# A change to a kernel

A Trainium2 kernel in raw Bass. Each change is traced through the code before it is run; then its result is given, and at the end why.

## The inputs

From the reference program:

~~~python
kernel_name = 'mk_prb_d1_jaxref_r8_406f87'
_drawn_inputs = setup_inputs
def setup_inputs(seed: int=0):
    np.random.seed(seed)
    _w = jnp.asarray
    def _L0_attn_setup():
        import jax, jax.numpy as jnp
        import numpy as np
        D_MODEL = 128
        H = 16
        BZ = 64
        key = jax.random.key(seed)
        ks = jax.random.split(key, 9)
        B, N = (4, 512)
        s = 1.0 / np.sqrt(D_MODEL)
        x = jax.random.normal(ks[0], (B, N, D_MODEL), jnp.float32)
        Wq = jax.random.normal(ks[1], (D_MODEL, D_MODEL), jnp.float32) * s
        Wk = jax.random.normal(ks[2], (D_MODEL, D_MODEL), jnp.float32) * s
        Wv = jax.random.normal(ks[3], (D_MODEL, D_MODEL), jnp.float32) * s
        Wo = jax.random.normal(ks[4], (D_MODEL, D_MODEL), jnp.float32) * s
        bq = jax.random.normal(ks[5], (D_MODEL,), jnp.float32) * 0.01
        bk = jax.random.normal(ks[6], (D_MODEL,), jnp.float32) * 0.01
        bv = jax.random.normal(ks[7], (D_MODEL,), jnp.float32) * 0.01
        bo = jax.random.normal(ks[8], (D_MODEL,), jnp.float32) * 0.01
        return {'x': x, 'Wq': Wq, 'bq': bq, 'Wk': Wk, 'bk': bk, 'Wv': Wv, 'bv': bv, 'Wo': Wo, 'bo': bo}
    _L0_attn_in = _L0_attn_setup()
    def _L0_ffn_setup():
        import jax, jax.numpy as jnp
        import numpy as np
        BS, L, D = (4, 256, 128)
        H, E, K = (8, 16, 2)
        HD = D // H
        I = 512 // H
        key = jax.random.key(seed)
        ks = jax.random.split(key, 10)
        s = lambda k, shp, fan: jax.random.normal(k, shp, jnp.float32) / np.sqrt(fan)
        return {'x': jax.random.normal(ks[0], (BS, L, D), jnp.float32), 'Wm': s(ks[1], (D, D), D), 'bm': jnp.zeros((D,), jnp.float32), 'expert_emb': jax.random.normal(ks[2], (HD, E), jnp.float32), 'W1': s(ks[3], (E, HD, I), HD), 'b1': jnp.zeros((E, I), jnp.float32), 'W2': s(ks[4], (E, I, HD), I), 'b2': jnp.zeros((E, HD), jnp.float32), 'Wo': s(ks[5], (D, D), D), 'bo': jnp.zeros((D,), jnp.float32)}
    _L0_ffn_in = _L0_ffn_setup()
    _d = {'L0_attn_x': _L0_attn_in['x'], 'L0_attn_Wq': _L0_attn_in['Wq'], 'L0_attn_bq': _L0_attn_in['bq'], 'L0_attn_Wk': _L0_attn_in['Wk'], 'L0_attn_bk': _L0_attn_in['bk'], 'L0_attn_Wv': _L0_attn_in['Wv'], 'L0_attn_bv': _L0_attn_in['bv'], 'L0_attn_Wo': _L0_attn_in['Wo'], 'L0_attn_bo': _L0_attn_in['bo'], 'L0_ffn_Wm': _L0_ffn_in['Wm'], 'L0_ffn_bm': _L0_ffn_in['bm'], 'L0_ffn_expert_emb': _L0_ffn_in['expert_emb'], 'L0_ffn_W1': _L0_ffn_in['W1'], 'L0_ffn_b1': _L0_ffn_in['b1'], 'L0_ffn_W2': _L0_ffn_in['W2'], 'L0_ffn_b2': _L0_ffn_in['b2'], 'L0_ffn_Wo': _L0_ffn_in['Wo'], 'L0_ffn_bo': _L0_ffn_in['bo']}
    _x0 = _d['L0_attn_x']
    _d['L0_attn_x'] = jax.random.normal(jax.random.fold_in(jax.random.key(seed), 1), (16, 512, 128), dtype=_x0.dtype)
    del _x0
    return _d
def setup_inputs(seed=0):
    import zlib
    import numpy as np
    out = dict(_drawn_inputs(seed))
    spreads = {'L0_ffn_bm': (0.0, 0.1),
     'L0_ffn_b1': (0.0, 0.1),
     'L0_ffn_b2': (0.0, 0.1),
     'L0_ffn_bo': (0.0, 0.1)}
    factors = {'L0_attn_bq': 38.231, 'L0_attn_bk': 64.0, 'L0_attn_bv': 5.843, 'L0_attn_bo': 6.164}
    for name, (base, spread) in spreads.items():
        noise = np.random.default_rng([zlib.crc32(name.encode()), seed]).standard_normal(out[name].shape)
        drawn = base * np.exp(spread * noise) if base else spread * noise
        out[name] = jnp.asarray(drawn.astype(out[name].dtype))
    for name, factor in factors.items():
        out[name] = (out[name] * factor).astype(out[name].dtype)
    return out
~~~

## The kernel

This version passes the check below. Parts that the changes do not touch are left out, as marked.

~~~python
from contextlib import ExitStack
import concourse.bass as bass
from concourse import mybir
F32 = mybir.dt.float32
BF16 = mybir.dt.bfloat16
U32 = mybir.dt.uint32
ALU = mybir.AluOpType
ACT = mybir.ActivationFunctionType
AX = mybir.AxisListType
B, N, D = 16, 512, 128
P = 128
NT = N // P
AH, AD = 16, 8
NG = AH // 2
BZ = 64
NBK = N // BZ
FH, FD = 8, 16
NE, HID = 16, 64
NTILE = NE * HID // P
# ... lines 20 to 25 stand in the diff
GATE_ROWS = 3 * NE
BIG = 3.0e38
HEAD_ORDER = [0, 2, 4, 6, 1, 3, 5, 7]
GROUPS = FH * NTILE // 2
G_RING = 8
UNITS = [[(0, 0), (1, 128), (7, 320), (2, 512), (3, 768)], [(4, 0), (5, 256), (6, 512)]]
UNIT_WIDTH = [1024, 768]
PAIR_WIDTH = sum(UNIT_WIDTH)
def query_runs(m):
    if m < 3:
        return [(0, BZ * (m + 2))]
    last = min(m + 1, NBK - 1)
    return [(0, BZ), (BZ * (m - 1), BZ * (last - m + 2))]
def key_range(i):
    if i == 0:
        return 0, N
# ... lines 42 to 52 stand in the diff
    def up(self, k=1):
        self.n += k
        return self.base + self.n
    @property
    def now(self):
        return self.base + self.n
def over_batches(eng, counts, prologue, body):
    prologue()
    before = [c.n for c in counts]
    body(0, True)
    per = [c.n - k for c, k in zip(counts, before)]
    with eng.Fori(1, B - 1, 1) as b:
        for c, k, p in zip(counts, before, per):
            c.base, c.n = b * p + k, 0
        body(b, True)
    for c, k, p in zip(counts, before, per):
        c.base, c.n = (B - 1) * p + k, 0
    body(B - 1, False)
def wait(eng, sem, value):
    if not (isinstance(value, int) and value <= 0):
        eng.wait_ge(sem, value)
def program(nc, x, wq, bq, wk, bk, wv, bv, wo_a, wm, bm, emb, w1b1, w2, b2, wo_f, bo_a, bo_f,
            ident_d, gate_spread_d, head_sum_d, den_spread_d, rank_d, minus_d, zero_d, out):
    with ExitStack() as ctx:
        def sb(name, shape, dt=F32):
            return ctx.enter_context(nc.sbuf_tensor(name, shape, dt))
        def ps(name, shape):
            return ctx.enter_context(nc.psum_tensor(name, shape, F32))
        def sem(name):
            return ctx.enter_context(nc.semaphore(name))
# ... lines 83 to 88 stand in the diff
        emb_sb = sb("emb", [P, P])
# ... lines 90 to 96 stand in the diff
            "p (c n) -> p c n", c=3)
        w1_st = sb("w1_st", [FFN_ROWS + 3, NE * HID], BF16)
        w2_sb = sb("w2", [P, NTILE, 32])
        b2_sb = sb("b2", [P, P])
        ident = sb("ident", [P, P])
        gate_spread = sb("gate_spread", [P, 4, P], BF16)
        head_sum = sb("head_sum", [P, 2, 32])
        den_spread = sb("den_spread", [P, P])
# ... lines 105 to 114 left out
        xnT = sb("xnT", [P, N])
        q32, k32, t32, gT32 = (sb(n, [P, N]) for n in ("q32", "k32", "t32", "gT32"))
# ... lines 117 to 120 left out
        z, pz, c1, one1, z2, one2 = (sb(n, rt) for n in ("z", "pz", "c1", "one1", "z2", "one2"))
# ... lines 122 to 124 left out
        q_st = sb("q_st", [P, NG, N], BF16)
        k_dg = sb("k_dg", [P, 2, NG, N], BF16)
        v_dg = sb("v_dg", [P, NBK, NG, 32])
        gates = sb("gates", [P, 2, N])
        mx = sb("mx", [P, P])
        mT32, m_tmp = sb("mT32", [NG * NBK, P]), sb("m_tmp", [NG * NBK, P])
        m_parts = sb("m_parts", [NG * NBK, 3, P], BF16)
        combT = sb("combT", [P, N])
        o_sb = sb("o_sb", [P, 2, N])
        rden = sb("rden", [P, 2, N])
        o_nrm = sb("o_nrm", [P, 2, N])
        xr = sb("xr", [P, NT, D])
        xb = sb("xb", [P, NT, D])
        y = sb("y", [P, NT, D])
        ring = ps("ring", [P, 2, 2, N])
        u_bank, g_bank, s_bank, c_bank = (ps(n, [P, N]) for n in ("u_bank", "g_bank", "s_bank", "c_bank"))
        const_in = sem("const_in")
        made = sem("made")
        w1_split = sem("w1_split")
# ... lines 144 to 147 left out
        t_split, g_split, m_split = sem("t_split"), sem("g_split"), sem("m_split")
        t_in, g_in, qk_in, m_in = sem("t_in"), sem("g_in"), sem("qk_in"), sem("m_in")
        pz_ready = sem("pz_ready")
        gate_ready = sem("gate_ready")
        v_ready = sem("v_ready")
        ring_full, ring_free = sem("ring_full"), sem("ring_free")
        u_full, u_free = sem("u_full"), sem("u_free")
        g_full, g_free = sem("g_full"), sem("g_free")
        s_full, s_free = sem("s_full"), sem("s_free")
# ... lines 157 to 162 stand in the diff
        out_rows = out.rearrange("(b t p) d -> b p t d", p=P, t=NT)
        loads = [
            (wm_sb[:, :], wm), (ident[:, :], ident_d), (wq_sb[:, :], wq), (wk_sb[:, :], wk),
            (bias3[:, 0:1], bq), (bias3[:, 1:2], bk), (bias3[:, 2:3], bm), (emb_sb[:, :], emb),
            (w1raw[:, :], w1b1), (rank[:, :], rank_d.broadcast_to([P, NT * FH * NE])),
# ... lines 168 to 170 left out
            (wof_sb[:, :], wo_f), (woa_sb[:, :, :], wo_a),
            (bo_two[:, 0, :], bo_a.broadcast_to([P, D])), (bo_two[:, 1, :], bo_f.broadcast_to([P, D])),
        ]
        N_MADE = 7
# ... lines 175 to 184 stand in the diff
                sp.dma_start(xt[:, :, :], x_rows[b]).then_inc(x_in, 16)
            def restack_ffn():
                sp.wait_ge(t_split, t_s.up())
                for s, (part, _) in enumerate(TERMS):
                    sp.dma_start(t_st[FD * s:FD * (s + 1), :, :], t_parts[:, part, :]).then_inc(t_in, 16)
                sp.wait_ge(g_split, g_s.up())
                for ab in range(2):
                    for part in range(3):
                        r = HALF * ab + NE * part
                        sp.dma_start(g_st[r:r + NE, :, :],
                                     g_parts[HALF * ab:HALF * (ab + 1), part, :]).then_inc(g_in, 16)
            def restack_qk():
# ... lines 197 to 201 left out
                for ab in range(2):
                    for s, (part, _) in enumerate(TERMS):
                        r = HALF * ab + AD * s
                        sp.dma_start(q_st[r:r + AD, :, :],
                                     q_parts[HALF * ab:HALF * (ab + 1), part, :]).then_inc(qk_in, 16)
                sp.wait_ge(k_split, k_s.up())
                for ab in range(2):
                    for s, (_, part) in enumerate(TERMS):
# ... lines 210 to 217 stand in the diff
                sp.wait_ge(made, N_MADE)
                for ab in range(2):
                    r = HALF * ab + QK_ROWS
                    sp.dma_start(k_dg[r:r + 3, ab, :, :], minus_d).then_inc(w1_in, 16)
                sp.wait_ge(w1_split, 1)
                for s, (_, part) in enumerate(TERMS):
                    sp.dma_start(w1_st[FD * s:FD * (s + 1), :], w1parts[0:FD, part, :]).then_inc(w1_in, 16)
                for part in range(3):
# ... lines 226 to 256 stand in the diff
            def power():
                pool.wait_ge(var_ready, var_s.up())
                nc.gpsimd.tensor_tensor(rstd[:, :], var_eps[:, :], minus_half[:, :], ALU.pow).then_inc(rstd_ready, 1)
            zeros = zero_col[:, :].broadcast_to([P, N])
            def split(src, parts, done):
                link(nc.gpsimd.tensor_tensor(parts[:, 0, :], src, zeros, ALU.add))
# ... lines 263 to 275 stand in the diff
                nc.gpsimd.memset(zero_col[:, :], 0.0).then_inc(made, 1)
                nc.gpsimd.memset(minus_half[:, :], -0.5).then_inc(made, 1)
                nc.gpsimd.memset(q_st[:, :, :].bitcast(U32), 0).then_inc(made, 1)
                nc.gpsimd.memset(k_dg[:, :, :, :].bitcast(U32), 0).then_inc(made, 1)
                pool.wait_ge(const_in, 16 * len(loads))
                pool.wait_ge(made, N_MADE)
# ... lines 282 to 325 stand in the diff
            x_s, r_s, sf, cf, uf, gf, pz_s = (Count() for _ in range(7))
            m_s, t_s, g_s, t_in_s, g_in_s, m_in_s, xb_s, y_s, comb_s, v_s, o_s = (Count() for _ in range(11))
            counts = [step, x_s, r_s, sf, cf, uf, gf, pz_s, m_s, t_s, g_s, t_in_s, g_in_s, m_in_s, xb_s, y_s,
# ... lines 329 to 332 left out
            def split(src, parts, tmp, done):
                link(nc.vector.tensor_copy(parts[:, 0, :], src))
                link(nc.vector.tensor_tensor(tmp, src, parts[:, 0, :], ALU.subtract))
                link(nc.vector.tensor_copy(parts[:, 1, :], tmp))
                nc.vector.tensor_tensor(parts[:, 2, :], tmp, parts[:, 1, :], ALU.subtract).then_inc(done, 1)
            def norm_stats():
# ... lines 339 to 346 left out
                nc.vector.tensor_scalar(var_eps[:, :], mean_var[:, :, 1], EPS, None, ALU.add).then_inc(var_ready, 1)
            def normalise():
                dve.wait_ge(rstd_ready, r_s.up())
                for j in range(NT):
# ... lines 351 to 359 stand in the diff
                dve.wait_ge(c_free, cf.now)
                wait(dve, t_in, t_in_s.now)
# ... lines 362 to 373 stand in the diff
            def per_head(k, spread=True):
                v = top[:, k, :].rearrange("p (r h) -> p r h", h=4)
                return v.unsqueeze(3).broadcast_to([P, R, 4, NE]) if spread else v
            def route():
                dve.wait_ge(s_full, sf.up())
# ... lines 379 to 392 left out
                link(nc.vector.tensor_tensor(c1[:, :], one1[:, :], one2[:, :], ALU.add))
                dve.wait_ge(pz_ready, pz_s.up())
                link(nc.vector.tensor_reduce(per_head(4, False), by_expert(pz), AX.X, ALU.add))
                link(nc.vector.reciprocal(top[:, 5, :], top[:, 4, :]))
# ... lines 397 to 405 stand in the diff
                dve.wait_ge(g_split, g_s.up())
            def take_v():
                dve.wait_ge(s_full, sf.up())
                for m in range(NBK):
                    for ab in range(2):
                        rows = slice(HALF * ab, HALF * (ab + 1))
                        src = s_bank[rows, m * HALF:(m + 1) * HALF].rearrange("p (g d) -> p g d", d=AD)
                        bias = bv_sb[rows, HALF * ab:HALF * (ab + 1)].rearrange("p (g d) -> p g d", d=AD)
# ... lines 414 to 426 stand in the diff
                nc.vector.tensor_copy(mT32[:, :], s_bank[rows, 0:P]).then_inc(s_free, 1)
                dve.wait_ge(s_free, sf.now)
                wait(dve, m_in, m_in_s.now)
                m_in_s.up(16 * 6)
# ... lines 431 to 461 stand in the diff
                nc.vector.memset(v_dg[:, :, :, :], 0.0).then_inc(made, 1)
                nc.vector.memset(mx[:, :], 0.0)
                dve.wait_ge(made, N_MADE)
                for ab in range(2):
                    rows = slice(HALF * ab, HALF * (ab + 1))
                    ins = nc.vector.memset(v_dg[rows, :, :, 16 * ab + AD:16 * ab + AD + 1], 1.0)
# ... lines 468 to 512 stand in the diff
            mm = nc.tensor.matmul
            xn_s, s_uses, c_uses, u_uses, g_uses, ring_uses = (Count() for _ in range(6))
            gate_s, hid_s, prob_s, gated_s, t_in_s, g_in_s, qk_s, m_s, o_s, on_s, y_s = (Count() for _ in range(11))
            counts = [xn_s, s_uses, c_uses, u_uses, g_uses, ring_uses, gate_s, hid_s, prob_s, gated_s, t_in_s, g_in_s,
                      qk_s, m_s, o_s, on_s, y_s]
            def claim(free, uses):
                wait(pe, free, uses.now)
                uses.up()
            def turn_xn():
# ... lines 522 to 525 left out
                ins.then_inc(s_full, 1)
            def project(weight, bank, free, uses, full):
                claim(free, uses)
                mm(bank[:, :], weight[:, :], xnT[:, :], start=True, stop=True).then_inc(full, 1)
            def project_t():
# ... lines 531 to 547 stand in the diff
                    for ab in range(2):
                        ins = mm(s_bank[HALF * ab:HALF * (ab + 1), m * HALF:(m + 1) * HALF],
# ... lines 550 to 567 stand in the diff
                    ins = mm(ring[:, gi % 2, a, :], w1_st[:, t * P:(t + 1) * P], t_st[:, h, :], start=True, stop=True)
                ins.then_inc(ring_full, 1)
            def second(n):
                h, u = HEAD_ORDER[n // 2], n % 2
                claim(g_free, g_uses)
                mm(g_bank[:, :], gate_spread[0:HALF + GATE_ROWS, 2 * (h % 2) + u, :], g_st[0:HALF + GATE_ROWS, h // 2, :],
                   start=True, stop=True).then_inc(g_full, 1)
                claim(u_free, u_uses)
                pe.wait_ge(hid_ready, hid_s.now + 2 * (n + 1))
                for a in range(4):
                    t = 4 * u + a
# ... lines 579 to 593 stand in the diff
                        for ab in range(2):
                            ins = mm(ring[HALF * ab:HALF * (ab + 1), n, bank, c0:c0 + width],
                                     k_dg[:, ab, g, m * BZ:(m + 1) * BZ], q_st[:, g, lo:lo + width],
# ... lines 597 to 603 stand in the diff
                        n = next(k for k in range(2) if m in [a for a, _ in UNITS[k]])
                        col = dict(UNITS[n])[m] + n * UNIT_WIDTH[0]
# ... lines 606 to 673 stand in the diff
                        if g == 0:
                            pe.wait_ge(hid_ready, hid_s.now + n - 1)
                        else:
# ... lines 677 to 705 stand in the diff
    import numpy as _np
# ... lines 707 to 722 left out
        for ab in range(2):
# ... lines 724 to 731 left out
    for ab in range(2):
        for part in range(3):
            for e in range(NE):
                gate_spread[ab, NE * part + e, ab, e // 8, e % 8, :] = 1
    head_sum = _np.zeros((NE // 2, FD, 2, 2, FD), f32)
    for o in range(FD):
        for ab in range(2):
            head_sum[:, o, ab, ab, o] = 1
    den_spread = _np.zeros((8, 16, 8, 16), f32)
# ... lines 741 to 765 left out
~~~

## The check

Each version is built for the chip and then run in the instruction-level simulator with its race detector on. The run must end, and the outputs must be finite and agree with the reference within bounds. A version can fail by a data race, a semaphore race, a deadlock, NaN or inf, wrong values, a read of memory that it has not written, or a refusal by the build. The simulator fills memory that was never written with NaN and refuses most reads of bytes that still belong to an earlier tile.

## Change 1, to the kernel above

~~~diff
--- before.py
+++ after.py
@@ -20,6 +20,7 @@
 EPS = 1e-5
 SCALE = float(AD) ** -0.5
 TERMS = [(0, 0), (0, 1), (0, 2), (1, 0), (1, 1), (2, 0)]
+QK_DMAS = 2 + 4 * len(TERMS)
 QK_ROWS = len(TERMS) * AD
 HALF = 64
 FFN_ROWS = len(TERMS) * FD
@@ -42,11 +43,12 @@
     return BZ * (i - 1), BZ * min(i + 2, NBK)
 CHUNKS = [[(0, 0)], [(1, 0), (2, 192), (7, 384)], [(3, 0), (4, 192)], [(5, 0), (6, 192)]]
 REDUCES = [[(0, 0, 1, 512)], [(1, 0, 2, 192), (7, 384, 1, 128)], [(3, 0, 2, 192)], [(5, 0, 2, 192)]]
-FIRST_CHUNK_GROUP = 11
-C_PREP = 3
-C_USES = 1 + C_PREP + 2
-S_PREP = 3
-S_USES = 1 + 4 * NG + 1 + S_PREP + 1
+FIRST_CHUNK = 10
+MAX_AT = FIRST_CHUNK + 2 * NG + 1
+LAG = 5
+OUT_AT = 8
+PREP_S, PREP_C, OUT_S, OUT_C = 3, 3, 1, 2
+GELU_S, GELU_C = 2 * NG + 2, 2 * NG + 1
 class Count:
     def __init__(self):
         self.base, self.n = 0, 0
@@ -83,6 +85,7 @@
         wq_sb, wk_sb, wv_sb, wm_sb, wof_sb = (sb(n, [P, D]) for n in ("wq", "wk", "wv", "wm", "wof"))
         woa_sb = sb("woa", [P, 2, D])
         bias3 = sb("bias3", [P, 3])
+        bq_scaled = sb("bq_scaled", [P, 1])
         bv_sb = sb("bv", [P, D])
         bo_two = sb("bo_two", [P, 2, D])
         bo_sb = sb("bo", [P, D])
@@ -90,7 +93,8 @@
         arena = sb("arena", [P, 2 * G_RING * 2 * N])
         hid = arena[:, 0:G_RING * 2 * N].rearrange("p (r a n) -> p r a n", a=2, n=N)
         gated = arena[:, G_RING * 2 * N:].rearrange("p (h n) -> p h n", n=N)
-        prob = arena[:, 0:NG * PAIR_WIDTH].rearrange("p (g w) -> p g w", g=NG)
+        prob_half = [arena[:, h * G_RING * 2 * N:h * G_RING * 2 * N + 4 * PAIR_WIDTH].rearrange(
+            "p (g w) -> p g w", g=4) for h in range(2)]
         w1raw = arena[0:FD + 1, 0:NE * HID]
         w1tmp = arena[0:FD + 1, NE * HID:2 * NE * HID]
         w1parts = arena[0:FD + 1, 2 * NE * HID:4 * NE * HID].bitcast(BF16)[:, 0:3 * NE * HID].rearrange(
@@ -157,6 +161,7 @@
         c_full, c_free = sem("c_full"), sem("c_free")
         hid_ready, gated_ready, prob_ready = sem("hid_ready"), sem("gated_ready"), sem("prob_ready")
         comb_ready, o_ready, on_ready = sem("comb_ready"), sem("o_ready"), sem("on_ready")
+        gates_ready = sem("gates_ready")
         xb_ready, y_out = sem("xb_ready"), sem("y_out")
         dve_done, act_done, pool_done = sem("dve_done"), sem("act_done"), sem("pool_done")
         x_rows = x.rearrange("(b t p) d -> b p t d", p=P, t=NT)
@@ -175,10 +180,9 @@
         block = ctx.enter_context(nc.Block())
         @block.sync
         def _(sp):
-            x_used, xr_used, y_seen = Count(), Count(), Count()
+            x_used, xr_used, c_seen, ring_seen = Count(), Count(), Count(), Count()
             q_s, k_s, t_s, g_s, m_s = Count(), Count(), Count(), Count(), Count()
-            ring_seen = Count()
-            counts = [x_used, xr_used, y_seen, q_s, k_s, t_s, g_s, m_s, ring_seen]
+            counts = [x_used, xr_used, c_seen, ring_seen, q_s, k_s, t_s, g_s, m_s]
             def load_x(b):
                 wait(sp, xn_ready, x_used.now)
                 x_used.up()
@@ -210,8 +214,18 @@
                         r = HALF * ab + AD * s
                         sp.dma_start(k_dg[r:r + AD, ab, :, :],
                                      k_parts[HALF * ab:HALF * (ab + 1), part, :]).then_inc(qk_in, 16)
+            def place_max():
+                sp.wait_ge(m_split, m_s.up())
+                for ab in range(2):
+                    for part in range(3):
+                        r = HALF * ab + QK_ROWS + part
+                        sp.dma_start(q_st[r:r + 1, :, :],
+                                     m_parts[:, part, HALF * ab:HALF * (ab + 1)]).then_inc(m_in, 16)
+                ring_seen.up(GROUPS + 2 * NG)
+            def store(b):
+                sp.wait_ge(c_free, c_seen.up(OUT_C))
+                sp.dma_start(out_rows[b], y[:, :, :]).then_inc(y_out, 16)
             def prologue():
-                y_seen.up(S_PREP)
                 load_x(0)
                 for dst, src in loads:
                     sp.dma_start(dst, src).then_inc(const_in, 16)
@@ -226,31 +240,30 @@
                     r = FFN_ROWS + part
                     sp.dma_start(w1_st[r:r + 1, :], w1parts[FD:FD + 1, part, :]).then_inc(w1_in, 16)
                 restack_ffn()
+                restack_qk()
+                place_max()
+                c_seen.up(PREP_C + GELU_C)
             def body(b, more):
-                restack_qk()
+                if more:
+                    load_x(b + 1)
                 wait(sp, xb_ready, xr_used.now)
                 xr_used.up()
                 sp.dma_start(xr[:, :, :], x_rows[b]).then_inc(xr_in, 16)
                 if more:
-                    load_x(b + 1)
-                sp.wait_ge(m_split, m_s.up())
-                for ab in range(2):
-                    for part in range(3):
-                        r = HALF * ab + QK_ROWS + part
-                        sp.dma_start(q_st[r:r + 1, :, :],
-                                     m_parts[:, part, HALF * ab:HALF * (ab + 1)]).then_inc(m_in, 16)
-                ring_seen.up(GROUPS + 2 * NG)
+                    restack_ffn()
+                    restack_qk()
+                    c_seen.up(PREP_C)
+                store(b)
                 if more:
-                    restack_ffn()
-                sp.wait_ge(s_free, y_seen.up(S_USES if more else S_USES - S_PREP))
-                sp.dma_start(out_rows[b], y[:, :, :]).then_inc(y_out, 16)
+                    place_max()
+                    c_seen.up(GELU_C)
             over_batches(sp, counts, prologue, body)
             sp.wait_ge(y_out, 16 * B)
         @block.gpsimd
         def _(pool):
             step = Count()
-            var_s, q_s, k_s, xr_s, q_in_s, s_s, c_s = (Count() for _ in range(7))
-            counts = [step, var_s, q_s, k_s, xr_s, q_in_s, s_s, c_s]
+            var_s, q_s, k_s, xr_s, q_in_s, c_s = (Count() for _ in range(6))
+            counts = [step, var_s, q_s, k_s, xr_s, q_in_s, c_s]
             def link(ins):
                 ins.then_inc(pool_done, 1)
                 pool.wait_ge(pool_done, step.up())
@@ -263,13 +276,13 @@
                 link(nc.gpsimd.tensor_tensor(qk_tmp[:, :], src, parts[:, 0, :], ALU.subtract))
                 link(nc.gpsimd.tensor_tensor(parts[:, 1, :], qk_tmp[:, :], zeros, ALU.add))
                 nc.gpsimd.tensor_tensor(parts[:, 2, :], qk_tmp[:, :], parts[:, 1, :], ALU.subtract).then_inc(done, 1)
-            def split_qk(q_use, k_use):
+            def split_qk():
                 wait(pool, qk_in, q_in_s.now)
-                q_in_s.up(26 * 16)
-                pool.wait_ge(s_free, s_s.up(q_use))
+                q_in_s.up(QK_DMAS * 16)
+                pool.wait_ge(c_free, c_s.up(2))
                 split(q32[:, :], q_parts, q_split)
                 pool.wait_ge(q_split, q_s.up())
-                pool.wait_ge(c_free, c_s.up(k_use))
+                pool.wait_ge(c_free, c_s.up())
                 split(k32[:, :], k_parts, k_split)
                 pool.wait_ge(k_split, k_s.up())
             def prologue():
@@ -282,44 +295,87 @@
                 nc.gpsimd.tensor_tensor(bo_sb[:, :], bo_two[:, 0, :], bo_two[:, 1, :], ALU.add).then_inc(made, 1)
                 pool.wait_ge(made, N_MADE + 1)
                 power()
-                split_qk(S_PREP, C_PREP)
+                split_qk()
+                c_s.up(GELU_C)
             def body(b, more):
+                if more:
+                    power()
                 pool.wait_ge(xr_in, xr_s.up(16))
-                wait(pool, s_free, s_s.now)
+                pool.wait_ge(c_free, c_s.now)
                 for j in range(NT):
                     ins = nc.gpsimd.tensor_tensor(xb[:, j, :], xr[:, j, :], bo_sb[:, :], ALU.add)
                 ins.then_inc(xb_ready, 1)
                 if more:
-                    power()
-                    split_qk(S_USES - 1, C_USES - 2)
-                    s_s.up()
-                    c_s.up(2)
+                    split_qk()
+                    c_s.up(OUT_C + GELU_C)
             over_batches(pool, counts, prologue, body)
         @block.scalar
         def _(act):
-            ring_s, l2_s, z_s, xnT_s, used = Count(), Count(), Count(), Count(), Count()
-            counts = [ring_s, l2_s, z_s, xnT_s, used]
-            def gate_exp(use=S_PREP - 1, later=1):
-                act.wait_ge(s_free, z_s.up(use))
-                z_s.up(later)
+            ring_s, l2_s, g_s, s_s, c_s, o1_s = (Count() for _ in range(6))
+            counts = [ring_s, l2_s, g_s, s_s, c_s, o1_s]
+            def take_xnT():
+                act.wait_ge(s_full, s_s.up())
+                nc.scalar.activation(xnT[:, :], s_bank[:, :], ACT.Identity).then_inc(s_free, 1)
+            def gate_exp():
+                act.wait_ge(s_free, s_s.up())
                 nc.scalar.activation(pz[:, :], z[:, :], ACT.Exp).then_inc(pz_ready, 1)
+                s_s.up()
+            def take_q():
+                act.wait_ge(c_full, c_s.up(2))
+                nc.scalar.activation(q32[:, :], c_bank[:, :], ACT.Identity, bias=bq_scaled[:, :],
+                                     scale=SCALE).then_inc(c_free, 1)
+            def take_k():
+                act.wait_ge(c_full, c_s.up())
+                nc.scalar.activation(k32[:, :], c_bank[:, :], ACT.Identity, bias=bias3[:, 1:2]).then_inc(c_free, 1)
+            def copy_gates(n):
+                act.wait_ge(g_full, g_s.up())
+                if n >= 2:
+                    act.wait_ge(u_free, l2_s.now + n - 1)
+                nc.scalar.activation(gates[:, n % 2, :], g_bank[:, :], ACT.Identity).then_inc(g_free, 1)
+            def gelu_phase():
+                for gi in range(GROUPS + LAG):
+                    if gi < GROUPS:
+                        act.wait_ge(ring_full, ring_s.up())
+                        if gi >= G_RING and gi % 2 == 0:
+                            act.wait_ge(u_full, l2_s.now + (gi - G_RING) // 2 + 1)
+                        nc.scalar.activation(hid[:, gi % G_RING, :, :], ring[:, gi % 2, :, :],
+                                             ACT.Gelu).then_inc(hid_ready, 1)
+                    if gi >= LAG and (gi - LAG) % 2 == 0:
+                        copy_gates((gi - LAG) // 2)
+                l2_s.up(2 * FH)
+                s_s.up(GELU_S)
+                c_s.up(GELU_C)
+            def prologue():
+                act.wait_ge(const_in, 16 * len(loads))
+                nc.scalar.mul(bq_scaled[:, :], bias3[:, 0:1], SCALE).then_inc(act_done, 1)
+                act.wait_ge(act_done, 1)
+                take_xnT()
+                gate_exp()
+                take_q()
+                take_k()
+                gelu_phase()
             def body(b, more):
-                for gi in range(GROUPS):
-                    act.wait_ge(ring_full, ring_s.up())
-                    if gi % 2 == 0:
-                        wait(act, u_full, l2_s.now + (gi - G_RING) // 2 + 1 if gi >= G_RING else l2_s.now)
-                    nc.scalar.activation(hid[:, gi % G_RING, :, :], ring[:, gi % 2, :, :], ACT.Gelu).then_inc(hid_ready, 1)
-                    used.up()
-                l2_s.up(2 * FH + 1)
                 for g in range(NG):
                     for n in range(2):
                         act.wait_ge(ring_full, ring_s.up())
                         at = n * UNIT_WIDTH[0]
                         src = ring[:, n, :, :].rearrange("p a n -> p (a n)")[:, 0:UNIT_WIDTH[n]]
-                        nc.scalar.activation(prob[:, g, at:at + UNIT_WIDTH[n]], src, ACT.Exp).then_inc(prob_ready, 1)
-                    if more and g == 3:
-                        gate_exp(S_USES - 2, 2)
-            over_batches(act, counts, gate_exp, body)
+                        nc.scalar.activation(prob_half[g // 4][:, g % 4, at:at + UNIT_WIDTH[n]], src,
+                                             ACT.Exp).then_inc(prob_ready, 1)
+                    if more and g == 1:
+                        take_xnT()
+                    if more and g == 5:
+                        gate_exp()
+                    if more and g == 6:
+                        take_q()
+                if more:
+                    take_k()
+                    s_s.up(OUT_S)
+                    c_s.up(OUT_C)
+                    l2_s.up()
+                    g_s.up()
+                    gelu_phase()
+            over_batches(act, counts, prologue, body)
         @block.vector
         def _(dve):
             step = Count()
@@ -351,9 +407,6 @@
                     ins = nc.vector.tensor_scalar(xn[:, j, :], xt[:, j, :], mean_var[:, j, 0:1], rstd[:, j:j + 1],
                                                   ALU.subtract, ALU.mult)
                 ins.then_inc(xn_ready, 1)
-            def take_xnT():
-                dve.wait_ge(s_full, sf.up())
-                nc.vector.tensor_copy(xnT[:, :], s_bank[:, :]).then_inc(s_free, 1)
             def take_t():
                 dve.wait_ge(c_full, cf.up())
                 nc.vector.tensor_scalar(t32[:, :], c_bank[:, :], bias3[:, 2:3], None, ALU.add).then_inc(c_free, 1)
@@ -362,12 +415,6 @@
                 t_in_s.up(16 * len(TERMS))
                 split(t32[:, :], t_parts, dve_tmp[:, :], t_split)
                 dve.wait_ge(t_split, t_s.up())
-            def take_q():
-                dve.wait_ge(s_full, sf.up())
-                nc.vector.tensor_scalar(q32[:, :], s_bank[:, :], bias3[:, 0:1], SCALE, ALU.add, ALU.mult).then_inc(s_free, 1)
-            def take_k():
-                dve.wait_ge(c_full, cf.up())
-                nc.vector.tensor_scalar(k32[:, :], c_bank[:, :], bias3[:, 1:2], None, ALU.add).then_inc(c_free, 1)
             R = NT * FH // 4
             def by_expert(t):
                 return t[:, :].rearrange("p (r e h) -> p r h e", r=R, h=4)
@@ -397,9 +444,9 @@
                 link(nc.vector.tensor_tensor(z2[:, :], pz[:, :], c1[:, :], ALU.mult))
                 nc.vector.tensor_tensor(by_expert(c1), by_expert(z2), per_head(5), ALU.mult).then_inc(gate_ready, 1)
             def take_gates():
-                dve.wait_ge(c_full, cf.up())
-                nc.vector.tensor_copy(gT32[:, :], c_bank[:, :]).then_inc(c_free, 1)
-                dve.wait_ge(c_free, cf.now)
+                dve.wait_ge(s_full, sf.up())
+                nc.vector.tensor_copy(gT32[:, :], s_bank[:, :]).then_inc(s_free, 1)
+                dve.wait_ge(s_free, sf.now)
                 wait(dve, g_in, g_in_s.now)
                 g_in_s.up(16 * 6)
                 split(gT32[:, :], g_parts, dve_tmp[:, :], g_split)
@@ -414,13 +461,14 @@
                         ins = nc.vector.tensor_tensor(v_dg[rows, m, :, 16 * ab:16 * ab + AD], src, bias, ALU.add)
                 ins.then_inc(s_free, 1)
             def take_max(g, c):
-                dve.wait_ge(s_full, sf.up())
+                bank, full, free, cnt = ((s_bank, s_full, s_free, sf), (c_bank, c_full, c_free, cf))[c % 2]
+                dve.wait_ge(full, cnt.up())
                 for i, col, n, width in REDUCES[c]:
                     at = g * NBK + i
                     ins = nc.vector.tensor_reduce(mx[:, at:at + n],
-                                                  s_bank[:, col:col + n * width].rearrange("p (n w) -> p n w", n=n),
+                                                  bank[:, col:col + n * width].rearrange("p (n w) -> p n w", n=n),
                                                   AX.X, ALU.max)
-                ins.then_inc(s_free, 1)
+                ins.then_inc(free, 1)
             def take_mT():
                 rows = slice(0, NG * NBK)
                 dve.wait_ge(s_full, sf.up())
@@ -431,31 +479,52 @@
                 split(mT32[:, :], m_parts, m_tmp[:, :], m_split)
                 dve.wait_ge(m_split, m_s.up())
             def gate_half(n):
-                dve.wait_ge(g_full, gf.up())
-                nc.vector.tensor_copy(gates[:, n % 2, :], g_bank[:, :]).then_inc(g_free, 1)
-                dve.wait_ge(g_free, gf.now)
+                dve.wait_ge(g_free, gf.up())
                 dve.wait_ge(u_full, uf.up())
                 nc.vector.tensor_tensor(gated[:, n, :], u_bank[:, :], gates[:, n % 2, :], ALU.mult).then_inc(u_free, 1)
             def take_comb():
                 dve.wait_ge(c_full, cf.up())
                 nc.vector.tensor_copy(combT[:, :], c_bank[:, :]).then_inc(c_free, 1)
             def take_o(grp):
-                bank, full, free, cnt = ((u_bank, u_full, u_free, uf), (g_bank, g_full, g_free, gf))[grp]
-                dve.wait_ge(full, cnt.up())
+                bank, full, free = ((u_bank, u_full, u_free), (g_bank, g_full, g_free))[grp]
+                dve.wait_ge(full, uf.up() if grp == 0 else gf.now)
                 nc.vector.tensor_copy(o_sb[:, grp, :], bank[:, :]).then_inc(free, 1)
             def normalise_o(grp):
-                dve.wait_ge(c_full, cf.up())
-                nc.vector.reciprocal(rden[:, grp, :], c_bank[:, :]).then_inc(c_free, 1)
-                dve.wait_ge(c_free, cf.now)
+                bank, full, free, cnt = ((c_bank, c_full, c_free, cf), (s_bank, s_full, s_free, sf))[grp]
+                dve.wait_ge(full, cnt.up())
+                nc.vector.reciprocal(rden[:, grp, :], bank[:, :]).then_inc(free, 1)
+                dve.wait_ge(free, cnt.now)
                 nc.vector.tensor_tensor(o_nrm[:, grp, :], o_sb[:, grp, :], rden[:, grp, :], ALU.mult).then_inc(on_ready, 1)
             def finish():
                 dve.wait_ge(xb_ready, xb_s.up())
                 wait(dve, y_out, y_s.now)
                 y_s.up(16)
-                dve.wait_ge(s_full, sf.up())
-                ins = nc.vector.tensor_tensor(y[:, :, :].rearrange("p t d -> p (t d)"), s_bank[:, :],
-                                              xb[:, :, :].rearrange("p t d -> p (t d)"), ALU.add)
-                ins.then_inc(s_free, 1)
+                dve.wait_ge(c_full, cf.up())
+                nc.vector.tensor_tensor(y[:, :, :].rearrange("p t d -> p (t d)"), c_bank[:, :],
+                                        xb[:, :, :].rearrange("p t d -> p (t d)"), ALU.add).then_inc(c_free, 1)
+            def gelu_phase(with_out):
+                half = chunk = 0
+                for gi in range(GROUPS + LAG):
+                    if gi == 0:
+                        take_v()
+                        if with_out:
+                            take_o(1)
+                    if with_out and gi in (1, 2):
+                        normalise_o(gi - 1)
+                    if with_out and gi == OUT_AT:
+                        finish()
+                    if FIRST_CHUNK <= gi < FIRST_CHUNK + 2 * NG:
+                        take_max(chunk // 4, chunk % 4)
+                    if gi >= LAG and (gi - LAG) % 2 == 0:
+                        gate_half(half)
+                        half += 1
+                    if FIRST_CHUNK <= gi < FIRST_CHUNK + 2 * NG:
+                        take_max((chunk + 1) // 4, (chunk + 1) % 4)
+                        chunk += 2
+                    if gi == MAX_AT:
+                        take_mT()
+                assert half == 2 * FH and chunk == 4 * NG
+                take_comb()
             def prologue():
                 nc.vector.memset(t_st[:, :, :], 1.0).then_inc(made, 1)
                 nc.vector.memset(g_st[:, :, :].bitcast(U32), 0).then_inc(made, 1)
@@ -468,45 +537,35 @@
                 link(ins)
                 dve.wait_ge(const_in, 16 * len(loads))
                 norm_stats()
-                split(w1raw[:, :], w1parts, w1tmp[:, :], w1_split)
+                split(w1raw, w1parts, w1tmp, w1_split)
                 normalise()
-                take_xnT()
+                sf.up()
                 take_t()
                 route()
-                take_q()
+                cf.up()
                 take_gates()
-                take_k()
+                cf.up()
+                gelu_phase(False)
             def body(b, more):
-                half = 0
-                chunk = 0
-                take_v()
-                for gi in range(GROUPS + 3):
-                    while chunk < 4 * NG and gi < GROUPS and FIRST_CHUNK_GROUP + chunk // 2 <= gi:
-                        take_max(chunk // 4, chunk % 4)
-                        chunk += 1
-                    if gi >= 3 and gi % 2 == 1 or gi == GROUPS + 2:
-                        pass
-                    if gi % 2 == 1 and gi >= 3:
-                        gate_half(half)
-                        half += 1
-                    if gi == FIRST_CHUNK_GROUP + 2 * NG:
-                        take_mT()
-                assert half == 2 * FH
-                take_comb()
                 if more:
                     norm_stats()
                     normalise()
-                    take_xnT()
+                    sf.up()
                     take_t()
                     route()
-                    take_q()
+                    cf.up()
+                take_o(0)
+                if more:
                     take_gates()
-                    take_k()
-                take_o(0)
-                normalise_o(0)
-                take_o(1)
-                normalise_o(1)
-                finish()
+                    cf.up()
+                    gf.up()
+                    gelu_phase(True)
+                else:
+                    gf.up()
+                    take_o(1)
+                    normalise_o(0)
+                    normalise_o(1)
+                    finish()
             over_batches(dve, counts, prologue, body)
         @block.tensor
         def _(pe):
@@ -531,17 +590,17 @@
                 wait(pe, s_free, s_uses.now)
                 project(wm_sb, c_bank, c_free, c_uses, c_full)
             def logits():
-                wait(pe, c_free, c_uses.now)
+                pe.wait_ge(c_free, c_uses.now)
                 claim(s_free, s_uses)
                 for j in range(NT):
                     ins = mm(s_bank[:, j * P:(j + 1) * P], t32[:, j * P:(j + 1) * P], emb_sb[:, :], start=True, stop=True)
                 ins.then_inc(s_full, 1)
             def turn_gates():
                 pe.wait_ge(gate_ready, gate_s.up())
-                claim(c_free, c_uses)
+                claim(s_free, s_uses)
                 for j in range(NT):
-                    ins = nc.tensor.transpose(c_bank[:, j * P:(j + 1) * P], c1[:, j * P:(j + 1) * P], ident[:, :])
-                ins.then_inc(c_full, 1)
+                    ins = nc.tensor.transpose(s_bank[:, j * P:(j + 1) * P], c1[:, j * P:(j + 1) * P], ident[:, :])
+                ins.then_inc(s_full, 1)
             def values():
                 claim(s_free, s_uses)
                 for m in range(NBK):
@@ -550,18 +609,19 @@
                                  xnT[:, m * BZ:(m + 1) * BZ], wv_sb[:, HALF * ab:HALF * (ab + 1)], start=True, stop=True)
                 ins.then_inc(s_full, 1)
             def score_chunk(g, c):
-                claim(s_free, s_uses)
+                bank, full, free, uses = ((s_bank, s_full, s_free, s_uses), (c_bank, c_full, c_free, c_uses))[c % 2]
+                claim(free, uses)
                 for i, col in CHUNKS[c]:
                     lo, hi = key_range(i)
                     for ab in range(2):
-                        ins = mm(s_bank[HALF * ab:HALF * (ab + 1), col:col + hi - lo],
+                        ins = mm(bank[HALF * ab:HALF * (ab + 1), col:col + hi - lo],
                                  q_st[:, g, i * BZ:(i + 1) * BZ], k_dg[:, ab, g, lo:hi], start=True, stop=True)
-                ins.then_inc(s_full, 1)
+                ins.then_inc(full, 1)
             def turn_max():
+                pe.wait_ge(c_free, c_uses.now)
                 claim(s_free, s_uses)
                 nc.tensor.transpose(s_bank[:, 0:P], mx[:, :], ident[:, :]).then_inc(s_full, 1)
             def hidden(gi):
-                claim(ring_free, ring_uses) if False else None
                 h = HEAD_ORDER[gi // 4]
                 for a in range(2):
                     t = 2 * (gi % 4) + a
@@ -579,15 +639,18 @@
                     slot = (2 * n + a // 2) % G_RING
                     ins = mm(u_bank[32 * a:32 * (a + 1), :], w2_sb[:, t, :], hid[:, slot, a % 2, :], start=True, stop=True)
                 ins.then_inc(u_full, 1)
-            def combine(group):
+            def combine():
                 pe.wait_ge(u_free, u_uses.now)
-                for u in range(2):
-                    for q in range(4):
-                        ins = mm(c_bank[32 * q:32 * (q + 1), :], head_sum[:, group, :], gated[:, 8 * group + 2 * q + u, :],
-                                 start=False, stop=(group == 1 and u == 1), skip_group_check=True)
-                return ins
+                claim(c_free, c_uses)
+                mm(c_bank[:, :], b2_sb[:, :], gT32[:, :], start=True, stop=False, skip_group_check=True)
+                for group in range(2):
+                    for u in range(2):
+                        for q in range(4):
+                            ins = mm(c_bank[32 * q:32 * (q + 1), :], head_sum[:, group, :],
+                                     gated[:, 8 * group + 2 * q + u, :],
+                                     start=False, stop=(group == 1 and u == 1), skip_group_check=True)
+                ins.then_inc(c_full, 1)
             def shifted(g, n):
-                wait(pe, prob_ready if g or n else ring_free, 0)
                 for m, col in UNITS[n]:
                     for lo, width in query_runs(m):
                         bank, c0 = col // N, col % N
@@ -597,7 +660,9 @@
                                      start=True, stop=True)
                         col += width
                 ins.then_inc(ring_full, 1)
-            def attend(grp, ms, first, last):
+            def attend(grp, ms):
+                if 0 in ms:
+                    claim((u_free, g_free)[grp], (u_uses, g_uses)[grp])
                 bank = (u_bank, g_bank)[grp]
                 for m in ms:
                     for lo, width in query_runs(m):
@@ -606,68 +671,75 @@
                         off = 0 if lo == 0 else BZ
                         for q in range(4):
                             ins = mm(bank[32 * q:32 * (q + 1), lo:lo + width], v_dg[:, m, 4 * grp + q, :],
-                                     prob[:, 4 * grp + q, col + off:col + off + width],
+                                     prob_half[grp][:, q, col + off:col + off + width],
                                      start=(m == 0), stop=(m == NBK - 1), skip_group_check=True)
-                if last:
+                if NBK - 1 in ms:
                     ins.then_inc((u_full, g_full)[grp], 1)
             def spread_den(grp):
-                wait(pe, (u_free, g_free)[grp], (u_uses, g_uses)[grp].now)
+                bank, full, free, uses = ((c_bank, c_full, c_free, c_uses), (s_bank, s_full, s_free, s_uses))[grp]
+                claim(free, uses)
+                pe.wait_ge((u_free, g_free)[grp], (u_uses, g_uses)[grp].now)
+                mm(bank[:, :], den_spread[:, :], o_sb[:, grp, :], start=True, stop=True).then_inc(full, 1)
+            def project_out():
                 claim(c_free, c_uses)
-                mm(c_bank[:, :], den_spread[:, :], o_sb[:, grp, :], start=True, stop=True).then_inc(c_full, 1)
-            def project_out():
-                claim(s_free, s_uses)
                 pe.wait_ge(on_ready, on_s.up(2))
                 for j in range(NT):
                     tok = slice(j * P, (j + 1) * P)
-                    mm(s_bank[:, tok], combT[:, tok], wof_sb[:, :], start=True, stop=False)
+                    mm(c_bank[:, tok], combT[:, tok], wof_sb[:, :], start=True, stop=False)
                     for grp in range(2):
-                        ins = mm(s_bank[:, tok], o_nrm[:, grp, tok], woa_sb[:, grp, :], start=False, stop=(grp == 1))
-                ins.then_inc(s_full, 1)
+                        ins = mm(c_bank[:, tok], o_nrm[:, grp, tok], woa_sb[:, grp, :], start=False, stop=(grp == 1))
+                ins.then_inc(c_full, 1)
+            def gelu_phase(with_out):
+                half = chunk = 0
+                for gi in range(GROUPS + LAG):
+                    if gi < GROUPS:
+                        if gi == 0:
+                            pe.wait_ge(t_in, t_in_s.up(16 * len(TERMS)))
+                        if gi < 2:
+                            if with_out:
+                                pe.wait_ge(prob_ready, prob_s.now + gi - 1)
+                        else:
+                            pe.wait_ge(hid_ready, hid_s.now + gi - 1)
+                        hidden(gi)
+                    if gi == 0:
+                        values()
+                    if with_out:
+                        if gi < 4:
+                            attend(1, [2 * gi, 2 * gi + 1])
+                            if gi == 0:
+                                spread_den(0)
+                        if gi == 4:
+                            spread_den(1)
+                        if gi == OUT_AT:
+                            project_out()
+                    if gi == LAG:
+                        pe.wait_ge(g_in, g_in_s.up(16 * 6))
+                    if gi == FIRST_CHUNK:
+                        pe.wait_ge(qk_in, qk_s.up(16 * QK_DMAS))
+                    if FIRST_CHUNK <= gi < FIRST_CHUNK + 2 * NG:
+                        score_chunk(chunk // 4, chunk % 4)
+                    if gi >= LAG and (gi - LAG) % 2 == 0:
+                        second(half)
+                        half += 1
+                    if FIRST_CHUNK <= gi < FIRST_CHUNK + 2 * NG:
+                        score_chunk((chunk + 1) // 4, (chunk + 1) % 4)
+                        chunk += 2
+                    if gi == MAX_AT:
+                        turn_max()
+                hid_s.up(GROUPS)
+                combine()
             def prologue():
                 pe.wait_ge(const_in, 16 * len(loads))
                 pe.wait_ge(made, N_MADE)
                 turn_xn()
                 project_t()
                 logits()
-                project(wq_sb, s_bank, s_free, s_uses, s_full)
+                project(wq_sb, c_bank, c_free, c_uses, c_full)
                 turn_gates()
                 project(wk_sb, c_bank, c_free, c_uses, c_full)
                 pe.wait_ge(w1_in, 16 * 11)
+                gelu_phase(False)
             def body(b, more):
-                values()
-                pe.wait_ge(t_in, t_in_s.up(16 * len(TERMS)))
-                claim(c_free, c_uses)
-                mm(c_bank[:, :], b2_sb[:, :], gT32[:, :], start=True, stop=False, skip_group_check=True)
-                half, chunk = 0, 0
-                for gi in range(GROUPS + 3):
-                    if gi < GROUPS:
-                        if gi < 2:
-                            wait(pe, prob_ready, prob_s.now)
-                        else:
-                            pe.wait_ge(hid_ready, hid_s.now + gi - 1)
-                        hidden(gi)
-                    if gi == 2:
-                        pe.wait_ge(g_in, g_in_s.up(16 * 6))
-                    if gi == FIRST_CHUNK_GROUP:
-                        pe.wait_ge(qk_in, qk_s.up(16 * 26))
-                    while chunk < 4 * NG and gi < GROUPS and FIRST_CHUNK_GROUP + chunk // 2 <= gi:
-                        score_chunk(chunk // 4, chunk % 4)
-                        chunk += 1
-                        if chunk % 2 == 1:
-                            break
-                    if gi % 2 == 1 and gi >= 3:
-                        second(half)
-                        half += 1
-                    while chunk < 4 * NG and gi < GROUPS and FIRST_CHUNK_GROUP + chunk // 2 <= gi:
-                        score_chunk(chunk // 4, chunk % 4)
-                        chunk += 1
-                    if gi == FIRST_CHUNK_GROUP + 2 * NG:
-                        turn_max()
-                    if gi == 21:
-                        pe.wait_ge(u_free, u_uses.now)
-                        combine(0)
-                hid_s.up(GROUPS)
-                combine(1).then_inc(c_full, 1)
                 pe.wait_ge(m_in, m_s.up(16 * 6))
                 for g in range(NG):
                     for n in range(2):
@@ -677,29 +749,29 @@
                             pe.wait_ge(prob_ready, prob_s.now + 2 * g + n - 1)
                         shifted(g, n)
                     if more:
-                        if g == 0:
+                        if g == 1:
                             turn_xn()
-                        if g == 1:
+                        if g == 2:
                             project_t()
-                        if g == 2:
+                        if g == 3:
                             logits()
-                        if g == 3:
-                            project(wq_sb, s_bank, s_free, s_uses, s_full)
-                        if g == 6:
-                            turn_gates()
-                        if g == 7:
-                            project(wk_sb, c_bank, c_free, c_uses, c_full)
+                        if g == 5:
+                            project(wq_sb, c_bank, c_free, c_uses, c_full)
                     if g >= 4:
                         if g == 4:
                             pe.wait_ge(prob_ready, prob_s.now + 8)
-                            claim(u_free, u_uses)
-                        attend(0, [2 * (g - 4), 2 * (g - 4) + 1], g == 4, g == 7)
-                claim(g_free, g_uses)
-                pe.wait_ge(prob_ready, prob_s.up(2 * NG))
-                attend(1, range(NBK), True, True)
-                spread_den(0)
-                spread_den(1)
-                project_out()
+                        attend(0, [2 * (g - 4), 2 * (g - 4) + 1])
+                prob_s.up(2 * NG)
+                if more:
+                    project(wk_sb, c_bank, c_free, c_uses, c_full)
+                    turn_gates()
+                    gelu_phase(True)
+                else:
+                    pe.wait_ge(prob_ready, prob_s.now)
+                    attend(1, range(NBK))
+                    spread_den(0)
+                    spread_den(1)
+                    project_out()
             over_batches(pe, counts, prologue, body)
 def kernel(**inputs):
     import ml_dtypes as _ml
~~~

### Trace

1. Hunks in order:
   - Constants: QK_DMAS, FIRST_CHUNK=10, MAX_AT=27, LAG=5, OUT_AT=8 and the use counts.
   - Buffers: `bq_scaled` is new. `prob` becomes two `prob_half` views of `arena`. Semaphore `gates_ready` is added.
   - SP: restacks, `place_max` and `store` are reordered; the store waits on c_free.
   - Pool: `split_qk` and the xb add wait on c_free.
   - ACT: takes over xnT, q32, k32 and the gate copies, and gets its own `gelu_phase`.
   - DVE: gates go through s_bank, maxima alternate s_bank/c_bank, `finish` uses c_bank, and `gelu_phase(with_out)` is new.
   - PE: matching banks. The next batch's gelu phase now carries this batch's `attend(1)`, the `spread_den` calls and `project_out`.

2. Use counts per bank.
   - c_bank: project_t, wq, wk = 3; odd chunks 2·8 = 16 plus combine = 17; spread_den(0) and project_out = 2.
   - s_bank: turn_xn, logits, turn_gates = 3; values, 16 even chunks, turn_max = 18; spread_den(1) = 1.
   - These equal PREP, GELU and OUT. QK_DMAS = 2 + 24 = 26, the old literal.

3. Do the waits of SP and Pool name the right increments?
   - c_seen is 20 after the prologue, 23 after PREP_C, and the store waits for 25, which is `finish`.
   - Pool waits c_free ≥ 20 before xb, then 22 for q32 and 23 for k32. It ends at 42 = 20+3+2+17, matching PE.
   - The last body skips PREP_C on SP and waits 2 above the combine. All agree.

4. ACT counts.
   - s_s runs 1 (xnT), 2 (z), 3, then +18 = 21. The next body gives 22, 23, 24, 25, then 43, equal to 21+3+1+18.
   - c_s goes 2, 3, 20, then 22, 23, 25, 42.
   - l2_s and g_s add one for the attend use of u_bank and g_bank.
   - `bq_scaled` is written after const_in, and the act_done wait precedes its first read. SCALE·psum + SCALE·bq equals the old (psum + bq)·SCALE.

5. Does the gelu loop deadlock?
   - Seconds fall on gi = 5, 7, …, 35: sixteen. Chunks fall on gi = 10..25, two each: 32.
   - At gi = 5, `second(0)` needs hid_ready 2, already allowed by ACT groups 0 and 1.
   - ACT at gi = 8 needs u_full for second 0, issued by PE at gi = 5.
   - At gi = 35, copy 15 needs gate_half 13, which DVE does at gi = 31.
   - DVE at gi = 2 waits for `spread_den(1)`, which PE issues at gi = 4. PE reaches it with hid_ready 3 from ACT, which needs no later DVE step. No cycle appears.

6. ACT dropped `wait(act, u_full, ... else l2_s.now)` for gi < 8. Can hid overwrite live data?
   - hid is arena columns 0..8191, and `prob_half[0]` is 0..7167.
   - attend(0) precedes `hidden(0)` on PE, and ACT waits ring_full from `hidden`. The Trainium skill's TensorE page says MATMULs start and complete in program order, so attend(0)'s reads are over.
   - gated and `prob_half[1]` share columns from 8192. `gate_half(0)` waits u_full of the second at gi = 5, after attend(1) at gi = 0..3. The arena is covered.

7. ring and prob readiness in the overlapped phase.
   - `hidden(0)` waits for prob count 15, and `attend(1, [0, 1])` reads only unit 0, which that count covers.
   - `hidden(1)` waits for 16, before m = 2..7. Slot reuse and data are ready.

8. v_dg: which batch does it hold while attend(1) reads it?
   - `body(b, True)` on PE ends in `gelu_phase(True)`. At gi = 0 it issues `hidden(0)`, then `values()`, then `attend(1, [0, 1])`. attend(1) continues at gi = 1, 2, 3 with m = 2..7.
   - attend(1) multiplies batch b's probabilities by `v_dg[:, m, 4 * grp + q, :]`, so it needs groups 4..7 of batch b.
   - `values()` uses xnT, which take_xnT replaced with batch b+1 at g = 1. s_bank therefore holds batch b+1's values.

9. DVE side of the same point.
   - At gi = 0, `gelu_phase(True)` calls `take_v()` first. It does `dve.wait_ge(s_full, sf.up())`, then writes `v_dg[rows, m, :, 16 * ab:16 * ab + AD]` for all m and all eight groups.
   - v_dg is one buffer, `sb("v_dg", [P, NBK, NG, 32])`, with no batch index.
   - The awaited s_full increment is on the last `values()` matmul, which precedes attend(1) in PE order. It says nothing of those reads.

10. Does another wait close it?
   - `take_o(1)` waits on g_full, the completion of attend(1), but DVE calls it after `take_v()`.
   - take_gates precedes take_v and only shows turn_gates was issued, earlier still.
   - On PE, attend(1) at gi = 0 claims g_free, which the previous copy_gates met. It does not wait on s_free; the first s_free claim after values is `spread_den(1)` at gi = 4.
   - Thus DVE writes and PE reads of groups 4..7 are unordered for batch 0's output and every later one except the last, whose body uses `attend(1, range(NBK))` without take_v.

11. Did the replaced loop have this overlap? There `attend(1, range(NBK), True, True)` came before the next body's `values()` on PE, so s_full covered it. Moving attend(1) behind `values()` removed that order.

12. Other moved reads.
   - combine reads gT32 at the phase end. The next take_gates waits for a turn_gates issued after combine.
   - combT is read by project_out at gi = 8, before the take_comb at the end.
   - mx: turn_max now waits both c_free and s_free, covering both reduce streams.
   - place_max writes q_st only after m_split, past all chunks. The opening lines of restack_qk are left out.

13. Forecast: the counts, banks and arena aliases close. The v_dg overlap is unordered on every schedule from batch 0 onward. Batch b+1's or mixed values would follow, but the race detector meets the write/read pair first. A data race on v_dg between `take_v` and `attend(1)` is expected.

Verdict before the run: it fails with a data race (chance of passing: 4 in 100).

### Result

The version failed with a data race.

~~~text
RaceCondition: Single-core race (core 0)
WRITE(v_dg) without proper synchronization with prior op READ(v_dg) which is PE instruction #615, but this WRITE is only synchronized with PE instructions through #614.
Prior Instruction I-2713 :  PE Matmult wait:S[g_free]>=16 out=[dt.float32@g_bank_set:[[512, 32], [1, 128]]] in=[dt.float32@arena_set+8192:[[16384, 128], [1, 128]], dt.float32@v_dg_set+128:[[2048, 128], [1, 32]]] start_tensor_calc=True stop_tensor_calc=False tile_size=(128, 32) tile_position=(0, 0) 
Current Instruction I-1363 : DVE TensorTensor wait:S[s_full]>=25 out=[dt.float32@v_dg_set:[[2048, 64], [32, 8], [1, 8]]] in=[dt.float32@s_bank_set:[[512, 64], [1, 64]], dt.float32@bv_set:[[128, 64], [1, 64]]] op=AluOpType.add 
~~~

## Trying a fix

Steps 8 to 10 found it: `s_full>=25` covers PE through #614, the last `values()` matmul; #615 opens `attend(1)` on `v_dg`. The write needs the `g_full` increment of m = 7. `take_o(1)` already waits for it, so calling it before `take_v()` supplies the order.

~~~diff
--- before.py
+++ after.py
@@ -507,7 +507,7 @@
                 for gi in range(GROUPS + LAG):
                     if gi == 0:
-                        take_v()
                         if with_out:
                             take_o(1)
+                        take_v()
                     if with_out and gi in (1, 2):
                         normalise_o(gi - 1)
~~~

The `g_full` wait now covers every `attend(1)` read before `v_dg` is overwritten. The risk is a deadlock: PE must finish gi = 3 without `take_v()`. Its next `s_free` claim is `spread_den(1)` at gi = 4, and `spread_den(0)` needs only the earlier `take_o(0)` and `take_k()`. ACT reaches these groups without a new DVE step. All counts stay unchanged; a second fault hidden by the first remains the main doubt. Chance of passing: 88 in 100.

The patched version passed the check.

The run confirms that the order is complete and ends without deadlock; the patched version was not run on a chip. The patch cures the fault with one moved call and keeps attention inside the next gelu phase. It gives up the overlap of `take_v()` with `attend(1, ...)`. `normalise_o(0)` already came after those reads in the failing version, since `take_o(1)` stood before it on DVE there too.

## Why change 1 failed

The deciding rule is the Trainium skill's overview: engines run in parallel, and unsynchronised access to the same memory is a real hazard. A refill of a single buffer by another engine than its reader therefore needs a wait that implies its last old read. The original had this twice: PE issued the whole of `attend(1, ...)` before the next `values()`, and DVE called `take_o(1)` before `take_v()`.

A run on a chip would probably be harmed too: the later `attend(1, ...)` calls follow further `hidden(gi)` matmuls and their waits, so overwritten values are likely (not run).

The trace in hindsight. The forecast was right, and steps 8 to 10 decided it.

Step 4's count for `z` rests partly on `route` lines that are left out, and step 12 says that the opening lines of `restack_qk` are. The failing run stopped at the race, so it settles no doubt about counts, deadlock or the arena. The patched version keeps those counts, the arena views and PE's phase order, and ends correctly in the simulator. Step 5's schedule was thus run to the end with one DVE call moved.

To carry over. When a consumer's matmuls are moved into the next iteration's phase, check each single-buffered operand: the wait before its refill must follow the last old read on the reading engine, not merely the matmul that produced the new data.
